# A change to a kernel

A Trainium2 kernel in raw Bass. Each change is traced through the code before it is run; then its result is given, and at the end why.

## The inputs

From the reference program:

~~~python
kernel_name = 'mk_cond_seq_d2_seqx_r2_c563f6'
~~~

The reference program's inputs, by name, type and shape:

~~~text
x: float32 [8, 512, 512]
cond_2048: float32 [8, 1024]
mask_BxSx1_fk1: float32 [8, 512, 1]
mask_BxS_ff1: float32 [8, 512]
L0_cond_ln_w: float32 [512]
L0_cond_ln_b: float32 [512]
L0_cond_Wq: float32 [512, 512]
L0_cond_bq: float32 [512]
L0_cond_Wk: float32 [512, 512]
L0_cond_bk: float32 [512]
L0_cond_Wv: float32 [512, 512]
L0_cond_bv: float32 [512]
L0_cond_W_emb: float32 [1024, 1024]
L0_cond_b_emb: float32 [1024]
L0_cond_ln2_w: float32 [512]
L0_cond_ln2_b: float32 [512]
L0_cond_W_out: float32 [512, 512]
L0_cond_b_out: float32 [512]
L1_cond_norm_w: float32 [512]
L1_cond_norm_b: float32 [512]
L1_cond_q_w: float32 [512, 512]
L1_cond_q_b: float32 [512]
L1_cond_k_w: float32 [512, 512]
L1_cond_k_b: float32 [512]
L1_cond_v_w: float32 [512, 512]
L1_cond_v_b: float32 [512]
L1_cond_emb_w: float32 [1024, 1024]
L1_cond_emb_b: float32 [1024]
L1_cond_sb_norm_w: float32 [512]
L1_cond_sb_norm_b: float32 [512]
L1_cond_out_w: float32 [512, 512]
L1_cond_out_b: float32 [512]
~~~

## The kernel

This version passes the check below. Parts that the changes do not touch are left out, as marked.

~~~python
from contextlib import ExitStack
import concourse.bass as bass
from concourse import mybir
ALU = mybir.AluOpType
ACT = mybir.ActivationFunctionType
AX = mybir.AxisListType
F32 = mybir.dt.float32
FR = mybir.dt.float32r
B, T, D, TE = 8, 512, 512, 1024
NT = T // 128
NC = D // 128
EPS = 1e-5
NEG = 1000000.0
H0, H1 = 8, 16
NG = 4
RM, RX, RE = 96, 98, 100
class Counter:
    def __init__(self, handle):
        self.h, self.n = handle, 0
    def add(self, k):
        self.n += k
        return (self, self.n)
class Queues:
    def __init__(self, nc, ctx):
        self.nc, self.ctx, self.sems = nc, ctx, {}
        self.q = {e: [] for e in ("pe", "act", "dve", "pool", "sp")}
        self.seen = {e: {} for e in self.q}
    def sem(self, name):
        if name not in self.sems:
            self.sems[name] = Counter(self.ctx.enter_context(self.nc.semaphore("s_" + name)))
        return self.sems[name]
    def put(self, eng, fn, waits=(), sig=None):
        need = []
        for w in flat(waits):
            if self.seen[eng].get(w[0], 0) < w[1]:
                self.seen[eng][w[0]] = w[1]
                need.append(w)
        s = self.sem(sig) if sig else None
        step = 16 if eng == "sp" else 1
        self.q[eng].append((fn, need, s, step))
        return s.add(step) if s else None
    def run(self, eng, e):
        for fn, need, s, step in self.q[eng]:
            for c, v in need:
                e.wait_ge(c.h, v)
            ins = fn(e)
            if s:
                ins.then_inc(s.h, step)
def flat(ws):
    for w in ws:
        if w is None:
            continue
        if isinstance(w, tuple):
            yield w
        else:
            yield from flat(w)
def raw32(ap):
    return ap.bitcast(F32) if ap.dtype == FR else ap
class Ring:
    def __init__(self, bufs):
        self.bufs = bufs
        self.free = [(i, []) for i in range(len(bufs))]
    def take(self):
        assert self.free, "taken again before its readers were queued"
        i, w = self.free.pop(0)
        return i, self.bufs[i], w
    def release(self, i, *ticks):
        self.free.append((i, list(ticks)))
def interleave(*gens):
    live = [[g, (b - a) / total, a] for g, total, a, b in gens if g is not None]
    while live:
        it = min(live, key=lambda x: x[2])
        try:
            it[2] += next(it[0]) * it[1]
        except StopIteration:
            live.remove(it)
def chain(*gens):
    for g in gens:
        if g is not None:
            yield from g
def cond_two_layers(nc, A, out):
    ctx = ExitStack()
    with ctx:
        Q = Queues(nc, ctx)
        put = Q.put
        def sb(name, shape, dt=F32, c=ctx):
            return c.enter_context(nc.sbuf_tensor(name, shape, dt))
        md = nc.dram_tensor("mask_scratch", [2, B, T], F32, kind="Internal").ap()
        qkd = nc.dram_tensor("stack_scratch", [2, 2, 2, 128, T], F32, kind="Internal").ap()
        x1d = nc.dram_tensor("x1_scratch", [B, T, D], F32, kind="Internal").ap()
# ... lines 91 to 95 left out
        yb = sb("yb", [128, NT, D])
        sTh = sb("sTh", [128, NC, T], FR)
        sTl = sb("sTl", [128, NC, T], FR)
        tb = sb("tb", [128, D])
        ub = sb("ub", [128, D])
        vt = Ring([sb("vt0", [128, D]), sb("vt1", [128, D])])
        wr = Ring([sb(f"wr{i}", [128, D]) for i in range(4)])
        bvB = sb("bvB", [128, D])
        boB = sb("boB", [128, D])
        ident = sb("ident", [128, 128])
        ones = sb("ones", [128, 32])
# ... lines 107 to 109 left out
        bkc = sb("bkc", [128, NC])
        mk = sb("mk", [128, B, NT])
        mod = sb("mod", [128, 2, NC, B])
        cT = sb("cT", [128, 8, B])
# ... lines 114 to 122 left out
        ET = sb("ET", [128, NC, T], c=c0)
# ... lines 124 to 146 left out
        vf = sb("vf", [128, NT, D], c=c1)
        Pb = Ring([sb(f"Pb{i}", [128, 4, T], c=c1) for i in range(3)])
        rd = sb("rd", [128, NT, NG, 4], c=c1)
        sel = sb("sel", [128, 36], c=c1)
# ... lines 151 to 153 left out
        ps = [ctx.enter_context(nc.psum_tensor(f"ps{i}", [128, 512], F32)) for i in range(8)]
# ... lines 155 to 159 left out
        PV, DEN = ps[6], ps[7]
        t_c = put("pool", lambda e: e.memset(ones[:], 1.0), sig="ones")
        t_c0 = put("pool", lambda e: e.memset(ident[:], 0.0), sig="const")
        t_id = put("pool", lambda e: e.affine_select(out=ident[:], in_=ident[:], compare_op=ALU.not_equal,
                                                     fill=1.0, base=0, pattern=[[-1, 128]],
                                                     channel_multiplier=1), [t_c0], sig="const")
        t_mh = put("pool", lambda e: e.memset(mhalf[:], -0.5), sig="const")
        def load(name, dst, src, waits=()):
            dst, src = raw32(dst), raw32(src)
            return put("sp", lambda e: e.dma_start(dst, src), waits, sig=name)
        t_mk = load("l_mk", mk[:], A["mk"])
        t_cT = load("l_cT", cT[:], A["cT"])
        t = put("act", lambda e: e.activation(cS[:], cT[:], ACT.Tanh, scale=0.5), [t_cT], "c_tanh")
        t2 = put("dve", lambda e: e.tensor_scalar(cU[:], cT[:], 0.5, None, ALU.mult), [t_cT], "c_half")
        t_cS = put("dve", lambda e: e.scalar_tensor_tensor(out=cS[:], in0=cS[:], scalar=1.0, in1=cU[:],
                                                           op0=ALU.add, op1=ALU.mult), [t, t2], "c_silu")
        state = {"mod": [], "lnb": [], "cols": [], "bv": [], "bo": [], "bq": [], "bk": [], "w": {},
                 "lnb_use": []}
# ... lines 178 to 180 left out
        def prep_cols(L):
            t = load(f"l_cols{L}", cols[:, 0:16], A[f"cols{L}"], [state["cols"]])
            i, lb, lw = vt.take()
            for c in range(NC):
                tl = put("dve", lambda e, c=c: e.tensor_scalar(lb[:, c * 128:(c + 1) * 128], ident[:], 0.0,
                                                               cols[:, 4 + c:5 + c], ALU.mult, ALU.add),
                         [t, t_id, lw], "lnb_b")
            state["cols_in"], state["lnb_in"] = t, tl
            state["lnb"] = [i, lb]
            state["cols"], state["lnb_use"] = [tl], []
        def prep_cols_end():
            vt.release(state["lnb"][0], *state["lnb_use"])
        def prep_w(L, n, bk=None):
# ... lines 194 to 196 left out
            for kt_ in range(NC):
# ... lines 198 to 203 left out
                tl = put("dve", lambda e, a=lo, h=hi, r=raw, s=sc: e.scalar_tensor_tensor(
                    out=a, in0=r[:], scalar=s, in1=h.bitcast(F32), op0=ALU.mult, op1=ALU.subtract),
                    [tr, th, state["cols_in"], wfree[n]], "w_lo")
                if fold:
# ... lines 208 to 217 left out
            if not fold:
                tb_ = load(f"l_bo", boB[:], A[f"bo{L}"].partition_broadcast(128), [state["bo"]])
                state["bo_in"], state["bo"] = tb_, []
                return
            state["lnb_use"] += [tm]
            dst = bvB if n == "v" else bqB
            if n == "v" or (n == "q" and L == 0):
                tb_ = load(f"l_b{n}", dst[:], A[f"b{n}{L}"].partition_broadcast(128), [state["b" + n]])
                ta = put("dve", lambda e, d=dst, b_=bank: e.tensor_tensor(d[:], b_[:], d[:], ALU.add),
                         [tb_, tm], "b_row")
                bk.release(i, ta)
                state["b" + n + "_in"], state["b" + n] = ta, []
            else:
                col = bqc if n == "q" else bkc
                j, raw, rw = wr.take()
                tb_ = load(f"l_w{j}", raw[:], A[f"b{n}{L}"].partition_broadcast(128), rw)
                ta = put("dve", lambda e, r=raw, b_=bank: e.tensor_tensor(r[:], b_[:], r[:], ALU.add),
                         [tb_, tm], "b_row")
                bk.release(i, ta)
                for c in range(NC):
                    td = put("dve", lambda e, r=raw, c=c: e.tensor_tensor(
                        r[:, c * 128:(c + 1) * 128], r[:, c * 128:(c + 1) * 128], ident[:], ALU.mult),
                        [ta, t_id], "b_diag")
                tc = put("dve", lambda e, r=raw, k=col: e.tensor_reduce(
                    k[:], r[:].rearrange("p (c n) -> p c n", c=NC), AX.X, ALU.add),
                    [td, state["b" + n]], "b_col")
                wr.release(j, tc)
                state["b" + n + "_in"], state["b" + n] = tc, []
            yield 1.0
        def prep_mod(L, bk=None):
            bk = bk or work
            for half in range(2):
# ... lines 250 to 258 left out
                tb_ = load(f"l_w{j}", raw[0:B, :], A[f"be{L}"][half * 512:(half + 1) * 512].partition_broadcast(B), rw)
                ta = put("dve", lambda e, r=raw, b_=bank: e.tensor_tensor(r[0:B, :], b_[0:B, :], r[0:B, :], ALU.add),
                         [tb_, tm], "e_row")
                bk.release(i, ta)
# ... lines 263 to 269 left out
                if half == 0:
                    t1 = put("dve", lambda e, s=src: e.tensor_scalar(mod[:, 0], s, 1.0, 0.5, ALU.add, ALU.mult),
                             [tt, state["mod"]], "e_mod")
                    bk.release(i, t1)
                else:
                    for c in range(NC):
                        t2 = put("dve", lambda e, c=c, s=src: e.tensor_scalar(
                            mod[:, 1, c, :], s[:, c, :], 0.5, None, ALU.mult), [tt, state["mod"]], "e_mod")
                    bk.release(i, t2)
                    for c in range(NC):
                        t3 = put("dve", lambda e, c=c: e.scalar_tensor_tensor(
                            out=mod[:, 1, c, :], in0=mod[:, 0, c, :], scalar=cols[:, 12 + c:13 + c],
                            in1=mod[:, 1, c, :], op0=ALU.mult, op1=ALU.add), [t1, t2, state["cols_in"]], "e_mod")
                    for c in range(NC):
                        t3 = put("dve", lambda e, c=c: e.tensor_scalar(
                            mod[:, 0, c, :], mod[:, 0, c, :], cols[:, 8 + c:9 + c], None, ALU.mult),
                            [t3, state["cols_in"]], "e_mod")
                    state["mod_in"], state["mod"] = t3, []
# ... lines 288 to 291 left out
        def norm(src, dst, tin, tfree, nm_):
# ... lines 293 to 296 left out
            for t in range(NT):
                tg = put("dve", lambda e, t=t: e.bn_aggr(mv[:, p, t, :], st[:, p, t, :]),
                         [(ta[0], ta[1] - NT + 1 + t), lnfree[p]], "ln_mv")
            tv = put("dve", lambda e: e.tensor_scalar(ve[:, p, :], mv[:, p, :, 1], EPS, None, ALU.add), [tg], "ln_ve")
            tr = put("pool", lambda e: e.tensor_tensor(rs[:, p, :], ve[:, p, :], mhalf[:], ALU.pow), [tv, t_mh], "ln_rs")
            tn = put("dve", lambda e: e.scalar_tensor_tensor(out=nm[:, p, :], in0=mv[:, p, :, 0], scalar=-1.0,
                                                             in1=rs[:, p, :], op0=ALU.mult, op1=ALU.mult),
                     [tr, tg], "ln_nm")
            res = []
            for t in range(NT):
                res.append(put("pool", lambda e, t=t: e.tensor_scalar(
                    dst[:, t, :], src[:, t, :], rs[:, p, t:t + 1], nm[:, p, t:t + 1], ALU.mult, ALU.add),
                    [tn, tr, tfree], nm_))
            lnfree[p] = [res[-1]]
            return res
        def turn(bank, srcs, waits, name):
            for t, s in enumerate(srcs):
                r = put("pe", lambda e, t=t, s=s: e.transpose(bank[:, t * 128:(t + 1) * 128], s, ident[:]),
                        [waits, t_id], name)
            return r
        def product(bank, lh, ll, rh, rl, waits, name, kw=None):
            for k in range(NC):
                def f(e, k=k):
                    e.matmul(bank[:], lh(k), rh(k), start=(k == 0), stop=False)
                    e.matmul(bank[:], lh(k), rl(k), start=False, stop=False)
                    return e.matmul(bank[:], ll(k), rh(k), start=False, stop=(k == NC - 1))
                r = put("pe", f, [waits, kw[k]] if kw else waits, name)
                yield r
        xs = {"free": [], "T": None}
        def xbuf(L, b):
            return xin if L == 0 or b % 2 == 0 else vf
        def load_x(L, b, waits):
            src = A["x"] if L == 0 else x1d
            xs["in", L, b] = load(f"l_x{b % 2}", xbuf(L, b)[:],
                                  src[b].rearrange("(t p) d -> p t d", p=128), waits)
        def norm_x(L, b):
            buf = xbuf(L, b)
            xs["n", L, b] = norm(buf, buf, [xs["in", L, b]] * NT, [], "xn")
        def turn_x(L, b):
            buf = xbuf(L, b)
            xt = []
            for c in range(NC):
                i, bank, bw = work.take()
                tt = turn(bank, [buf[:, t, c * 128:(c + 1) * 128] for t in range(NT)], [xs["n", L, b], bw], "xn_tr")
                th = put("act", lambda e, c=c, b_=bank: e.copy(xTh[:, c, :], b_[:]), [tt, xs["free"]], "xT_hi")
                tl = put("dve", lambda e, c=c, b_=bank: e.tensor_tensor(
                    xTl[:, c, :], b_[:], xTh[:, c, :].bitcast(F32), ALU.subtract), [tt, th, xs["free"]], "xT_lo")
                work.release(i, th, tl)
                xt.append([th, tl])
                yield 0.8
            xs["turned", L, b] = [tt]
            xs["T"] = xt
            if L == 0 and b + 1 < B:
                load_x(0, b + 1, [tt])
        def channel_major(n, g):
            return (lambda k: Wh[n][:, k, g * 128:(g + 1) * 128], lambda k: Wl[n][:, k, g * 128:(g + 1) * 128],
                    lambda k: xTh[:, k, :], lambda k: xTl[:, k, :])
        def token_major(n, t):
            return (lambda k: xTh[:, k, t * 128:(t + 1) * 128], lambda k: xTl[:, k, t * 128:(t + 1) * 128],
                    lambda k: Wh[n][:, k, :], lambda k: Wl[n][:, k, :])
        ys = {}
        def norm_y(L, b, ty):
            ys["n"] = norm(yb, yb, ty, [], "yn")
        def silu_y(L, b):
            bk = aux2 if L == 0 else work
            ys["T"] = []
            xsrc = A["x"] if L == 0 else x1d
            for t in range(NT):
                j, xt, xw = wr.take()
                ys["x", t] = (j, xt, load(f"l_w{j}", xt[:], xsrc[b, t * 128:(t + 1) * 128, :], xw))
            for c in range(NC):
                i, bank, bw = bk.take()
                tt = turn(bank, [yb[:, t, c * 128:(c + 1) * 128] for t in range(NT)], [ys["n"], bw], "yn_tr")
                ta = put("act", lambda e, c=c, b_=bank: e.activation(
                    tb[:], b_[:], ACT.Tanh, scale=mod[:, 0, c, b:b + 1], bias=mod[:, 1, c, b:b + 1]),
                    [tt, state["mod_in"], yfree["t"]], "y_tanh")
                tu = put("dve", lambda e, c=c, b_=bank: e.tensor_scalar(
                    ub[:], b_[:], mod[:, 0, c, b:b + 1], mod[:, 1, c, b:b + 1], ALU.mult, ALU.add),
                    [tt, ta, state["mod_in"], yfree["s"]], "y_u")
                bk.release(i, ta, tu)
                tsf = put("dve", lambda e: e.scalar_tensor_tensor(out=ub[:], in0=tb[:], scalar=1.0, in1=ub[:],
                                                                 op0=ALU.add, op1=ALU.mult), [ta, tu], "y_s")
                yfree["t"] = [tsf]
                tsh = put("pool", lambda e, c=c: e.tensor_scalar(sTh[:, c, :], ub[:], 1.0, 0.0, ALU.mult, ALU.add),
                          [tsf, yfree["sT"]], "s_hi")
                tsl = put("pool", lambda e, c=c: e.tensor_tensor(sTl[:, c, :], ub[:], sTh[:, c, :].bitcast(F32),
                                                                 ALU.subtract), [tsf, tsh, yfree["sT"]], "s_lo")
                yfree["s"] = [tsl]
                ys["T"].append([tsh, tsl])
                yield 0.8
            yfree["yb"] = [tt]
            state["mod"] = [ta, tu]
        def out_y(L, b, tiles):
            bk = aux2 if L == 0 else work
            for t in tiles:
                j, xt, tx = ys["x", t]
                tx = put("pool", lambda e, x=xt: e.tensor_tensor(x[:], x[:], boB[:], ALU.add),
                         [tx, state["bo_in"]], "xb")
                i, bank, bw = bk.take()
                for tm in product(bank, lambda k, t=t: sTh[:, k, t * 128:(t + 1) * 128],
                                  lambda k, t=t: sTl[:, k, t * 128:(t + 1) * 128],
                                  lambda k: Wh["o"][:, k, :], lambda k: Wl["o"][:, k, :],
                                  [state["w"]["o"], bw], "o_mm", ys["T"]):
                    yield 0.65
                to = put("dve", lambda e, x=xt, b_=bank: e.tensor_tensor(x[:], b_[:], x[:], ALU.add), [tm, tx], "o_add")
                bk.release(i, to)
                dst = x1d if L == 0 else out
                tst = load(f"st{j}", dst[b, t * 128:(t + 1) * 128, :], xt[:], [to])
                wr.release(j, tst)
                stored.setdefault((L, b), []).append(tst)
            state["bo"] = [tx]
            yfree["sT"] = [tm]
            wfree["o"] = [tm]
        f0 = {"ET": [], "E": [], "v": [], "eq": [], "A": [], "qs": {0: [], 1: []}, "ks": {0: [], 1: []}}
        za = put("dve", lambda e: e.memset(Ah[:].bitcast(F32), 0.0), sig="a_set")
        zb = put("dve", lambda e: e.memset(Al[:].bitcast(F32), 0.0), sig="a_set")
        put("dve", lambda e: e.memset(Ah[0:64, :, 128:129].bitcast(F32), 1.0), [za], sig="a_set")
        t_as = put("dve", lambda e: e.memset(Ah[64:128, :, 129:130].bitcast(F32), 1.0), [za], sig="a_set")
        r0 = {}
        def k0(b):
            p = b % 2
            im, mrow_, mw = mB.take()
            tm_ = load("l_mB", mrow_[:], A["m0"][b].partition_broadcast(128), mw)
            tmb = put("dve", lambda e, m=mrow_: e.tensor_scalar(m[:], m[:], 1.0, NEG, ALU.subtract, ALU.mult), [tm_], "mB")
            for g in range(NC):
                i, bank, bw = work.take()
                for tm in product(bank, *channel_major("k", g), [state["w"]["k"], bw], "k_mm", xs["T"]):
                    yield 0.65
                j, kb, kw = vt.take()
                tk = put("dve", lambda e, k=kb, b_=bank, m=mrow_, g=g: e.tensor_tensor_reduce(
                    k[:], b_[:], m[:], 1.0, -3.0e38, ALU.add, ALU.max, kmx[:, p, g:g + 1]),
                    [tm, tmb, kw, f0["ks"][p]], "k_max")
                work.release(i, tk)
                t1 = put("dve", lambda e, g=g: e.tensor_tensor(kmb[:, p, g:g + 1], kmx[:, p, g:g + 1],
                                                               bkc[:, g:g + 1], ALU.add), [tk, state["bk_in"]], "k_mb")
                t1 = put("dve", lambda e, g=g: e.tensor_tensor(knb[:, p, g:g + 1], bkc[:, g:g + 1],
                                                               kmb[:, p, g:g + 1], ALU.subtract), [t1], "k_mb")
                te = put("act", lambda e, k=kb, g=g: e.activation(ET[:, g, :], k[:], ACT.Exp,
                                                                  bias=knb[:, p, g:g + 1],
                                                                  accum_out=ksm[:, p, g:g + 1]),
                         [tk, t1, f0["ET"], f0["ks"][p]], "k_exp")
                vt.release(j, te)
            mB.release(im, tk)
            wfree["k"] = [tm]
            state["bk"] = [t1]
            r0["ET", b] = [te]
            r0["krc", b] = put("dve", lambda e: e.reciprocal(krc[:, p, :], ksm[:, p, :]), [te, f0["ks"][p]], "k_rc")
        def v0(b):
            for t in range(NT):
                i, bank, bw = work.take()
                for tm in product(bank, *token_major("v", t), [state["w"]["v"], bw], "v_mm", xs["T"]):
                    yield 0.65
                j, vb, vw = vt.take()
                ta = put("dve", lambda e, v=vb, b_=bank: e.tensor_tensor(v[:], b_[:], bvB[:], ALU.add),
                         [tm, state["bv_in"], vw], "v_add")
                work.release(i, ta)
                th = put("act", lambda e, v=vb, t=t: e.activation(vh[:, t, :], v[:], ACT.Identity,
                                                                  scale=mk[:, b, t:t + 1]), [ta, t_mk, f0["v"]], "v_hi")
                tl = put("dve", lambda e, v=vb, t=t: e.scalar_tensor_tensor(
                    out=vl[:, t, :], in0=v[:], scalar=mk[:, b, t:t + 1], in1=vh[:, t, :].bitcast(F32),
                    op0=ALU.mult, op1=ALU.subtract), [ta, th, f0["v"]], "v_lo")
                vt.release(j, th, tl)
            wfree["v"] = [tm]
            state["bv"] = [ta]
            r0["v", b] = [th, tl]
        def q0(b):
            for t in range(NT):
# ... lines 464 to 466 left out
                j, qb, qw = vt.take()
                ta = put("dve", lambda e, v=qb, b_=bank: e.tensor_tensor(v[:], b_[:], bqB[:], ALU.add),
                         [tm, state["bq_in"], qw], "q_add")
                work.release(i, ta)
                v3 = qb[:].rearrange("p (h d) -> p h d", h=H0)
                tx = put("dve", lambda e, v=v3, t=t: e.tensor_reduce(qmx[:, t % 2, :], v, AX.X, ALU.max),
                         [ta, f0["qs"][t % 2]], "q_max")
                tsb = put("pool", lambda e, v=v3, t=t: e.tensor_tensor(
                    v, v, qmx[:, t % 2, :].unsqueeze(2).to_broadcast([128, H0, 64]), ALU.subtract), [tx], "q_sub")
                f0["qs"][t % 2] = [tsb]
                te = put("act", lambda e, v=qb, t=t: e.activation(eq[:, t, :], v[:], ACT.Exp), [tsb, f0["eq"]], "q_exp")
                vt.release(j, te)
            wfree["q"] = [tm]
# ... lines 480 to 482 left out
        def turn_e0(b):
            for t in range(NT):
                i, bank, bw = aux.take()
                tt = turn(bank, [ET[:, g, t * 128:(t + 1) * 128] for g in range(NC)], [r0["ET", b], bw], "E_tr")
                th = put("act", lambda e, t=t, b_=bank: e.copy(Eh[:, t, :], b_[:]), [tt, f0["E"]], "E_hi")
                tl = put("dve", lambda e, t=t, b_=bank: e.tensor_tensor(
                    El[:, t, :], b_[:], Eh[:, t, :].bitcast(F32), ALU.subtract), [tt, th, f0["E"]], "E_lo")
                aux.release(i, th, tl)
                yield 0.8
            f0["ET"] = [tt]
            r0["E", b] = [th, tl]
        def state0(b):
            p = b % 2
            i, bank, bw = aux.take()
            for g in range(NC):
                def f(e, g=g, b_=bank):
                    n = slice(g * 128, (g + 1) * 128)
                    for t in range(NT):
                        e.matmul(b_[:, n], Eh[:, t, n], vh[:, t, n], start=(t == 0), stop=False)
                        e.matmul(b_[:, n], Eh[:, t, n], vl[:, t, n], start=False, stop=False)
                        r = e.matmul(b_[:, n], El[:, t, n], vh[:, t, n], start=False, stop=(t == NT - 1))
                    return r
                ta = put("pe", f, [r0["E", b], r0["v", b], bw], "att")
                yield 0.65
# ... lines 507 to 509 left out
            for h in range(2):
                r_ = slice(64 * h, 64 * h + 64)
                tf = put("dve", lambda e, r_=r_, h=h, b3=b3: e.tensor_tensor(
                    Af[r_], b3[r_, :, 64 * h:64 * h + 64],
                    krc[r_, p, :].unsqueeze(2).to_broadcast([64, NC, 64]), ALU.mult),
                    [ta, r0["krc", b], f0["A"]], "A_sc")
                tz.append(tf)
                th2 = put("act", lambda e, r_=r_, h=h: e.copy(Ah[r_, :, 64 * h:64 * h + 64], Af[r_]),
                          [tf, f0["A"], t_as], "A_hi")
                tl2 = put("dve", lambda e, r_=r_, h=h: e.tensor_tensor(
# ... lines 520 to 525 left out
        def y0(b):
            held = None
            for g in range(NC + 1):
                nxt = None
                if g < NC:
# ... lines 531 to 533 left out
                    jl, al, wl_ = ql.take()
                    th = put("act", lambda e, a=ah, b_=bank: e.copy(a[:], b_[:]), [tt, wh_], "qT_hi")
                    tl = put("dve", lambda e, a=al, h=ah, b_=bank: e.tensor_tensor(
                        a[:], b_[:], h[:].bitcast(F32), ALU.subtract), [tt, th, wl_], "qT_lo")
# ... lines 538 to 540 left out
                if held is not None:
                    hg, jh, ah, jl, al, th, tl = held
                    for half in range(2):
                        i, bank, bw = aux2.take()
                        def f(e, half=half, g=hg, b_=bank, ah=ah, al=al):
                            for u in range(2):
                                t = 2 * half + u
                                n, o = slice(t * 128, (t + 1) * 128), b_[:, u * 130:(u + 1) * 130]
                                e.matmul(o, ah[:, n], Ah[:, g, :], start=True, stop=False)
                                e.matmul(o, ah[:, n], Al[:, g, :], start=False, stop=False)
                                r = e.matmul(o, al[:, n], Ah[:, g, :], start=False, stop=True)
                            return r
                        tm = put("pe", f, [th, tl, r0["A", b], bw], "y_mm")
                        y3 = bank[:, 0:260].rearrange("p (u n) -> p u n", u=2)
# ... lines 555 to 558 left out
                        ty = put("dve", lambda e, o4=o4, y3=y3: e.tensor_tensor(
                            o4.rearrange("p u (h d) -> p u h d", h=2),
                            y3[:, :, 0:128].rearrange("p u (h d) -> p u h d", h=2),
                            yrc[:].rearrange("p (u h) -> p u h", u=2).unsqueeze(3).to_broadcast([128, 2, 2, 64]),
                            ALU.mult), [tr, yfree["yb"]], "y_sc")
                        aux2.release(i, ty)
                        f0["yrc"] = [ty]
                        yield 0.45
                    qh.release(jh, tm)
                    ql.release(jl, tm)
                held = nxt
            f0["eq"] = [tt]
            f0["A"] = [tm]
            r0["y", b] = [ty] * NT
        s1 = {"stack": {0: [], 1: []}, "qsg": [], "ksg": [], "v": [], "Ps": [], "yT": [], "dT": [], "nx": {0: [], 1: []},
              "mr": [], "rd": [], "nxd": [], "pv": [], "den": []}
        r1 = {}
        mf = {}
        def begin1(after):
            im, mt_, mw = vt.take()
            mrow, mrh, mrl = mt_[0:B, :], sg["q"][0:B, 0, :], sg["q"][0:B, 1, :]
            tm_ = load("l_mr", mrow, A["m1"], mw)
            t1 = put("dve", lambda e: e.tensor_scalar(mrow, mrow, 1.0, NEG, ALU.subtract, ALU.mult), [tm_], "mr")
            t2 = put("act", lambda e: e.copy(mrh, mrow), [t1, after], "mr_hi")
            t3 = put("dve", lambda e: e.tensor_tensor(mrl, mrow, mrh.bitcast(F32), ALU.subtract),
                     [t1, t2, after], "mr_lo")
            mf["m"] = [load("l_mrs0", md[0], mrh, [t2]), load("l_mrs1", md[1], mrl, [t3])]
            s1["qsg"] = mf["m"]
            vt.release(im, t2, t3)
            for i in range(2):
                ta = put("dve", lambda e, i=i: e.memset(Qs[i][RM:RM + 32].bitcast(F32), 1.0), after, "st_set")
                tb_ = put("dve", lambda e, i=i: e.memset(Ks[i][RM:RM + 32].bitcast(F32), 1.0), after, "st_set")
                s1["stack"][i] = [ta, tb_]
            mf["after"] = after
        def v1(b, tiles=range(NT)):
            for t in tiles:
                i, bank, bw = work.take()
                for tm in product(bank, *token_major("v", t), [state["w"]["v"], bw], "v_mm", xs["T"]):
                    yield 0.65
                j, vb, vw = vt.take()
                ta = put("dve", lambda e, v=vb, b_=bank: e.tensor_tensor(v[:], b_[:], bvB[:], ALU.add),
                         [tm, state["bv_in"], vw], "v_add")
                work.release(i, ta)
                tv = put("pool", lambda e, v=vb, t=t: e.tensor_scalar(
                    xbuf(1, b)[:, t, :], v[:], mk[:, b, t:t + 1], 1.0, ALU.mult, ALU.mult),
                    [ta, t_mk1, xs["turned", 1, b], mf["after"]], "v_out")
                vt.release(j, tv)
            wfree["v"] = [tm]
            r1["v", b] = [tv]
        def qk1(b, g):
            par = (4 * b + g) % 2
            for n in "qk":
                col = bqc if n == "q" else bkc
                i, bank, bw = work.take()
                for tm in product(bank, *channel_major(n, g), [state["w"][n], bw], n + "_mm", xs["T"]):
                    yield 0.65
                hi, lo = sg[n][:, 0, :], sg[n][:, 1, :]
                th = put("act", lambda e, a=hi, b_=bank, c=col: e.activation(
                    a, b_[:], ACT.Identity, bias=c[:, g:g + 1]),
                    [tm, s1[n + "sg"], mf["after"], state["b" + n + "_in"]], n + "_hi")
                tl = put("dve", lambda e, a=lo, h=hi, b_=bank, c=col: e.scalar_tensor_tensor(
                    out=a, in0=b_[:], scalar=c[:, g:g + 1], in1=h.bitcast(F32),
                    op0=ALU.add, op1=ALU.subtract), [tm, th, s1[n + "sg"], mf["after"]], n + "_lo")
                work.release(i, th, tl)
                ts = load(f"stq_{n}{par}", qkd[par, "qk".index(n)].rearrange("s p n -> p s n"), sg[n][:],
                          [th, tl, r1.get(("ld", n, par))])
                s1[n + "sg"] = [ts]
                r1[n, b, g] = ts
            if g == NG - 1:
                xs["free"] = [tm]
        def stack1(b, g):
            par = (4 * b + g) % 2
            free = [s1["stack"][par], mf["after"]]
            r1["stack", b, g] = []
            for n, S, rows in (("q", Qs[par], (0, 0, 1)), ("k", Ks[par], (0, 1, 0))):
                for r, p in enumerate(rows):
                    td = load(f"stk{n}{par}", S[32 * r:32 * r + 32, :, :],
                              qkd[par, "qk".index(n), p].rearrange("(j r) n -> r j n", r=32),
                              [r1[n, b, g], free])
                r1["ld", n, par] = [td]
                r1["stack", b, g].append(td)
            if g < 2:
                td = load(f"stm{par}", Ks[par][RM:RM + 2, :, :],
                          md[:, b, :].unsqueeze(1).to_broadcast([2, 4, T]), [mf["m"], free])
                r1["stack", b, g].append(td)
        def max1(b, g):
            par = (4 * b + g) % 2
            for j in range(4):
                for t in range(NT):
                    i, bank, bw = sbank.take()
                    tm = put("pe", lambda e, j=j, t=t, b_=bank: e.matmul(
                        b_[:], Qs[par][0:RX, j, t * 128:(t + 1) * 128], Ks[par][0:RX, j, :], start=True, stop=True),
                        [r1["stack", b, g], bw], "S")
                    tx = put("dve", lambda e, j=j, t=t, b_=bank: e.tensor_reduce(
                        nx[:, par, j * NT + t:j * NT + t + 1], b_[:], AX.X, ALU.max, negate=True),
                        [tm, s1["nx"][par], mf["after"]], "S_max")
                    sbank.release(i, tx)
                    yield 0.216
            i, bank, bw = sbank.take()
            tt = put("pe", lambda e, b_=bank: e.transpose(b_[0:16, 0:128], nx[:, par, :], ident[:]), [tx, bw], "nx_tr")
            th = put("act", lambda e, b_=bank: e.copy(nxh[:], b_[0:16, 0:128]), [tt, s1["nxd"]], "nx_hi")
            tl = put("dve", lambda e, b_=bank: e.tensor_tensor(
                nxl[:], b_[0:16, 0:128], nxh[:].bitcast(F32), ALU.subtract),
                [tt, th, s1["nxd"]], "nx_lo")
            sbank.release(i, th, tl)
            s1["nx"][par] = [tt]
            for r, src in ((RX, nxh), (RX + 1, nxl)):
                td = load(f"nxd{par}", Qs[par][r:r + 1, :, :].rearrange("p j (t n) -> p (j t) n", t=NT),
                          src[:], [th, tl, tm])
            s1["nxd"] = [td]
            r1["nx", b, g] = [td]
        def att1(b, g, after_st):
            par = (4 * b + g) % 2
            prev = None
            def pv(m, pb, te):
                def f(e, m=m, pb=pb):
                    for j in range(4):
                        h = 4 * g + j
                        r = e.matmul(PV[32 * j:32 * j + 32, :], xbuf(1, b)[:, m, h * 32:(h + 1) * 32], pb[:, j, :],
                                     start=(m == 0), stop=(m == NT - 1))
                    return r
                return put("pe", f, [te, r1["v", b], s1["pv"]], "PV")
            tps = None
            for m in range(NT + 1):
                if m < NT:
                    ip, pb, pw = Pb.take()
                    te = []
                    for j in range(4):
                        i, bank, bw = tbank.take()
                        tm = put("pe", lambda e, j=j, m=m, b_=bank: e.matmul(
                            b_[:], Ks[par][0:RE, j, m * 128:(m + 1) * 128], Qs[par][0:RE, j, :], start=True, stop=True),
                            [r1["nx", b, g], bw], "ST")
                        te.append(put("act", lambda e, j=j, b_=bank, pb=pb: e.activation(
                            pb[:, j, :], b_[:], ACT.Exp), [tm, pw, mf["after"]], "P"))
                        tbank.release(i, te[-1])
                        yield 0.216
                    if m == NT - 1:
                        s1["stack"][par] = [tm]
                        if after_st is not None:
                            after_st()
                if prev is not None:
                    pm, pip, ppb, pte = prev
                    tpv = pv(pm, ppb, pte)
                    yield 1.1
                    if pm == 0:
                        ik, pk, tk = pip, ppb, tpv
                    else:
                        eng = "dve" if pm == 1 else "pool"
                        for j in range(4):
                            tps = put(eng, lambda e, j=j, a=pk, c=ppb: e.tensor_tensor(
                                a[:, j, :], a[:, j, :], c[:, j, :], ALU.add), [pte, tk, tps], f"Ps_{eng}")
                        Pb.release(pip, tpv, tps)
                if m < NT:
                    prev = (m, ip, pb, te)
            iy, yT, yw = vt.take()
            tcy = put("act", lambda e: e.copy(yT[:], PV[:]), [tpv, yw], "yT")
            if g == NG - 1 and b + 2 < B:
                load_x(1, b + 2, [tpv, stored[0, b + 2]])
            r1["tail", b, g] = (iy, yT, tcy, tps, ik, pk)
        def tail1(b, g):
            iy, yT, tcy, tps, ik, pk = r1["tail", b, g]
            ta = turn(PV, [yT[:, t * 128:(t + 1) * 128] for t in range(NT)], [tcy], "y1_tr")
            vt.release(iy, ta)
            ty = put("act", lambda e: e.copy(yb[:, :, g * 128:(g + 1) * 128],
                                             PV[:].rearrange("p (t n) -> p t n", t=NT)), [ta, yfree["yb"]], "y1")
            s1["pv"] = [ty]
            yield 1.2
            def f(e):
                for j in range(4):
                    r = e.matmul(DEN[32 * j:32 * j + 32, :], sel[:, 4 - g:36 - g], pk[:, j, :],
                                 start=(g == 0), stop=(g == NG - 1))
                return r
            td = put("pe", f, [tps, s1["den"], t_sel], "den")
            Pb.release(ik, td)
            yield 1.1
            if g == NG - 1:
                idt, dT, dw = vt.take()
                tcd = put("act", lambda e: e.copy(dT[:], DEN[:]), [td, dw], "dT")
                yield 1.0
                tb_ = turn(DEN, [dT[:, t * 128:(t + 1) * 128] for t in range(NT)], [tcd], "d1_tr")
                vt.release(idt, tb_)
                tr = put("dve", lambda e: e.reciprocal(
                    rd[:].rearrange("p t g j -> p t j g"),
                    DEN[:].rearrange("p (t j l) -> p t j l", t=NT, j=4)[:, :, :, 0:4]),
                    [tb_, s1["rd"], mf["after"]], "rd")
                s1["den"] = [tr]
                ys_ = []
                for t in range(NT):
                    ys_.append(put("dve", lambda e, t=t: e.tensor_tensor(
                        yb[:, t, :].rearrange("p (h l) -> p h l", h=H1),
                        yb[:, t, :].rearrange("p (h l) -> p h l", h=H1),
                        rd[:, t, :, :].rearrange("p g j -> p (g j)").unsqueeze(2).to_broadcast([128, H1, 32]),
                        ALU.mult), [ty, tr], "y1_sc"))
                s1["rd"] = [ys_[-1]]
                norm_y(1, b, ys_)
                yield 0.8
        def run(*gs):
            for _ in chain(*gs):
                pass
# ... lines 758 to 761 left out
        for b in range(B):
# ... lines 763 to 776 left out
            interleave((out_y(0, b - 1, range(NT)) if past else None, 10.4, 0, 1),
                       (turn_x(0, b + 1) if b + 1 < B else None, 3.2, 0, 0.9))
        t_mk1 = load("l_mk1", mk[:], A["mk1"], [r0["v", B - 1]])
        load_x(1, 0, [stored[0, 0], xs["turned", 0, B - 1]])
        norm_x(1, 0)
# ... lines 782 to 785 left out
        after = list(flat([f0["A"], f0["E"], f0["v"], f0["eq"], f0["ET"], f0["yrc"], f0["ks"][0], f0["ks"][1],
                           r0["krc", B - 1], f0["Aw"], state["bq"], state["bk"]]))
        t_sel = put("pool", lambda e: e.memset(sel[:], 0.0), after, "sel")
        t_sel = put("pool", lambda e: e.memset(sel[:, 4:5], 1.0), [t_sel], "sel")
        begin1(after)
        load_x(1, 1, [stored[0, 1], after])
# ... lines 792 to 835 left out
        def _(e):
            Q.run("sp", e)
        @block.gpsimd
        def _(e):
            Q.run("pool", e)
        @block.scalar
        def _(e):
            Q.run("act", e)
        @block.vector
        def _(e):
            Q.run("dve", e)
        @block.tensor
        def _(e):
            Q.run("pe", e)
def kernel(**inputs):
# ... lines 851 to 855 left out
    def col(v):
        return v.reshape(NC, 128).T
    def mcol(m):
        return np.ascontiguousarray(m.reshape(B, NT, 128).transpose(2, 0, 1))
    P0, P1 = "L0_cond_", "L1_cond_"
    a = {
        "x": g["x"],
        "m0": g["mask_BxSx1_fk1"].reshape(B, T),
        "m1": g["mask_BxS_ff1"],
        "mk": mcol(g["mask_BxSx1_fk1"]),
        "mk1": mcol(g["mask_BxS_ff1"]),
        "cT": np.ascontiguousarray(g["cond_2048"].T.reshape(8, 128, B).transpose(1, 0, 2)),
# ... lines 868 to 878 left out
    for n, v in a.items():
        v = np.ascontiguousarray(v)
        arrays["in_" + n] = v
        aps[n] = nc.dram_tensor("in_" + n, v.shape, mb.dt.from_np(v.dtype), kind="ExternalInput").ap()
    out = nc.dram_tensor("out_0", (B, T, D), mb.dt.float32, kind="ExternalOutput").ap()
    cond_two_layers(nc, aps, out)
    r = run_bass_kernel_spmd(nc, [arrays], core_ids=[0])
    return r.results[0]["out_0"]
~~~

## The check

Each version is built for the chip and then run in the instruction-level simulator with its race detector on. The run must end, and the outputs must be finite and agree with the reference within bounds. A version can fail by a data race, a semaphore race, a deadlock, NaN or inf, wrong values, a read of memory that it has not written, or a refusal by the build. The simulator fills memory that was never written with NaN and refuses most reads of bytes that still belong to an earlier tile.

## Change 1, to the kernel above

~~~diff
--- before.py
+++ after.py
@@ -14,6 +14,7 @@
 H0, H1 = 8, 16
 NG = 4
 RM, RX, RE = 96, 98, 100
+ADD = (("dve",) * 4, ("pool",) * 4, ("pool", "dve", "pool", "dve"))
 class Counter:
     def __init__(self, handle):
         self.h, self.n = handle, 0
@@ -377,21 +378,23 @@
                 tsf = put("dve", lambda e: e.scalar_tensor_tensor(out=ub[:], in0=tb[:], scalar=1.0, in1=ub[:],
                                                                  op0=ALU.add, op1=ALU.mult), [ta, tu], "y_s")
                 yfree["t"] = [tsf]
-                tsh = put("pool", lambda e, c=c: e.tensor_scalar(sTh[:, c, :], ub[:], 1.0, 0.0, ALU.mult, ALU.add),
+                tsh = put("act", lambda e, c=c: e.copy(sTh[:, c, :], ub[:]),
                           [tsf, yfree["sT"]], "s_hi")
                 tsl = put("pool", lambda e, c=c: e.tensor_tensor(sTl[:, c, :], ub[:], sTh[:, c, :].bitcast(F32),
                                                                  ALU.subtract), [tsf, tsh, yfree["sT"]], "s_lo")
                 yfree["s"] = [tsl]
                 ys["T"].append([tsh, tsl])
                 yield 0.8
+                j, xt, tx = ys["x", c]
+                tx = put("pool", lambda e, x=xt: e.tensor_tensor(x[:], x[:], boB[:], ALU.add),
+                         [tx, state["bo_in"]], "xb")
+                ys["x", c] = (j, xt, tx)
             yfree["yb"] = [tt]
             state["mod"] = [ta, tu]
         def out_y(L, b, tiles):
             bk = aux2 if L == 0 else work
             for t in tiles:
                 j, xt, tx = ys["x", t]
-                tx = put("pool", lambda e, x=xt: e.tensor_tensor(x[:], x[:], boB[:], ALU.add),
-                         [tx, state["bo_in"]], "xb")
                 i, bank, bw = bk.take()
                 for tm in product(bank, lambda k, t=t: sTh[:, k, t * 128:(t + 1) * 128],
                                   lambda k, t=t: sTl[:, k, t * 128:(t + 1) * 128],
@@ -599,8 +602,8 @@
                 ta = put("dve", lambda e, v=vb, b_=bank: e.tensor_tensor(v[:], b_[:], bvB[:], ALU.add),
                          [tm, state["bv_in"], vw], "v_add")
                 work.release(i, ta)
-                tv = put("pool", lambda e, v=vb, t=t: e.tensor_scalar(
-                    xbuf(1, b)[:, t, :], v[:], mk[:, b, t:t + 1], 1.0, ALU.mult, ALU.mult),
+                tv = put("act", lambda e, v=vb, t=t: e.activation(
+                    xbuf(1, b)[:, t, :], v[:], ACT.Identity, scale=mk[:, b, t:t + 1]),
                     [ta, t_mk1, xs["turned", 1, b], mf["after"]], "v_out")
                 vt.release(j, tv)
             wfree["v"] = [tm]
@@ -678,7 +681,11 @@
                                      start=(m == 0), stop=(m == NT - 1))
                     return r
                 return put("pe", f, [te, r1["v", b], s1["pv"]], "PV")
-            tps = None
+            def add(j, m, acc, pb, pte, tk):
+                eng = ADD[m - 1][j]
+                return put(eng, lambda e: e.tensor_tensor(acc[:, j, :], acc[:, j, :], pb[:, j, :], ALU.add),
+                           [pte[j], tk[j]], f"Ps_{eng}")
+            tk = None
             for m in range(NT + 1):
                 if m < NT:
                     ip, pb, pw = Pb.take()
@@ -692,6 +699,10 @@
                             pb[:, j, :], b_[:], ACT.Exp), [tm, pw, mf["after"]], "P"))
                         tbank.release(i, te[-1])
                         yield 0.216
+                        if m >= 2:
+                            tk[j] = add(j, m - 1, pk, ppb, pte, tk)
+                    if m >= 2:
+                        Pb.release(pip, tpv, *tk)
                     if m == NT - 1:
                         s1["stack"][par] = [tm]
                         if after_st is not None:
@@ -701,20 +712,17 @@
                     tpv = pv(pm, ppb, pte)
                     yield 1.1
                     if pm == 0:
-                        ik, pk, tk = pip, ppb, tpv
-                    else:
-                        eng = "dve" if pm == 1 else "pool"
-                        for j in range(4):
-                            tps = put(eng, lambda e, j=j, a=pk, c=ppb: e.tensor_tensor(
-                                a[:, j, :], a[:, j, :], c[:, j, :], ALU.add), [pte, tk, tps], f"Ps_{eng}")
-                        Pb.release(pip, tpv, tps)
+                        ik, pk, tk = pip, ppb, [tpv] * 4
                 if m < NT:
                     prev = (m, ip, pb, te)
+            for j in range(4):
+                tk[j] = add(j, NT - 1, pk, ppb, pte, tk)
+            Pb.release(pip, tpv, *tk)
             iy, yT, yw = vt.take()
             tcy = put("act", lambda e: e.copy(yT[:], PV[:]), [tpv, yw], "yT")
             if g == NG - 1 and b + 2 < B:
                 load_x(1, b + 2, [tpv, stored[0, b + 2]])
-            r1["tail", b, g] = (iy, yT, tcy, tps, ik, pk)
+            r1["tail", b, g] = (iy, yT, tcy, tk, ik, pk)
         def tail1(b, g):
             iy, yT, tcy, tps, ik, pk = r1["tail", b, g]
             ta = turn(PV, [yT[:, t * 128:(t + 1) * 128] for t in range(NT)], [tcy], "y1_tr")
~~~

### Trace

1. The hunks in order.
- A table `ADD` is added: four "dve", four "pool", then "pool", "dve", "pool", "dve".
- `silu_y`: the `s_hi` write of `sTh` moves from Pool to ScalarE. The `xb` add of `boB` into the `wr` tile moves here from `out_y`, with the new tick stored back in `ys["x", c]`.
- `out_y`: that add is removed; `tx` now comes from `ys`.
- `v1`: `v_out` moves from Pool to ScalarE, as Identity with a scale pointer.
- `att1`: a helper `add`, with per-j ticks `tk[j]`.
- `att1`: adds are placed inside the score loop for `m >= 2`, followed by `Pb.release(pip, tpv, *tk)`.
- `att1`: the old adds after `pv` are gone; a last round of adds and a release follow the loop; the tail tuple carries the list `tk`. Buffers: `Pb0..2`, semaphores `Ps_dve`, `Ps_pool`, `P`, `PV`.

2. `s_hi`. The new line is `e.copy(sTh[:, c, :], ub[:])`, waiting on `tsf` and `yfree["sT"]`. Is `ub` protected against the next `y_u`? That one waits on `yfree["s"] = [tsl]`, and `tsl` waits on `tsh`, so the ScalarE read of `ub` ends first. An FR output from a ScalarE copy is also what `xT_hi` does. The semaphore `s_hi` has only ScalarE increments left. This closes.

3. The moved `xb`. `NC` and `NT` are both 4, so every tile t = 0..3 gets its add. It waits on the load tick and on `state["bo_in"]`; `o_add` waits on `tx`, which is now the Pool tick read from `ys`. `state["bo"] = [tx]` still names the last add among the tiles. Does `prep_w` for "o" always precede `silu_y`? The calling order in `cond_two_layers` is left out, so this remains open and carries no weight.

4. `v_out` on ScalarE. `activation(..., ACT.Identity, scale=mk[:, b, t:t + 1])` has the same form as `v_hi`. It waits on `ta`, `t_mk1`, `xs["turned", 1, b]` and `mf["after"]`. `PV` waits on `r1["v", b]`, a tick of the same semaphore, now incremented by ScalarE alone. The Trainium skill gives ScalarE a strict FIFO queue, so the last tick covers the earlier ones. This closes.

5. `att1`, first group, by hand. Call the Ring slots S0, S1, S2, all free.
- m = 0: takes S0 and queues Exp ticks te0. `prev` is None. At the end `prev = (0, S0, pb0, te0)`.
- m = 1: takes S1 and queues te1. The `m >= 2` lines are skipped. Then `pm, pip, ppb, pte = prev` gives pm = 0, pip = S0, ppb = pb0, pte = te0; `tpv` is PV of m = 0; `ik, pk, tk = pip, ppb, [tpv] * 4`, so pk is S0. `prev = (1, S1, pb1, te1)`.
- m = 2: takes S2. Inside the j loop `tk[j] = add(j, m - 1, pk, ppb, pte, tk)` runs.

Which tile is `ppb` there? The unpacking of `prev` stands below the j loop, and its last execution was in m = 1. So `ppb` is still pb0, the same tile as `pk`. The adds are S0 + S0 on VectorE, in place of S0 + S1.

6. The release at m = 2. `if m >= 2: Pb.release(pip, tpv, *tk)` uses pip = S0, with ticks PV(0) and the four `Ps_dve` ticks. That frees the accumulator slot, although `ik` still holds it for `tail1`. The free list is [S0]. Then `prev` is unpacked to m = 1: pip = S1, ppb = pb1, pte = te1, and PV(1) is queued. `prev = (2, S2, pb2, te2)`.

7. m = 3. `Pb.take()` pops S0, with `pw` equal to PV(0) and the four `Ps_dve` ticks. No assertion fires. For each j:
- ScalarE: `e.activation(pb[:, j, :], b_[:], ACT.Exp)` writes S0[:, j, :], waiting on `tm`, `pw` and `mf["after"]`.
- Pool (`ADD[1]` is all "pool"): `acc[:, j, :] + pb[:, j, :]` reads and writes S0[:, j, :] and reads S1, waiting on `[pte[j], tk[j]]`, that is te1[j] and the `Ps_dve` tick from m = 2.

Does anything order these two? The Exp waits only for the `Ps_dve` ticks and PE ticks; the Pool add is queued later and is not in `pw`. The Pool add waits for `P` up to te1[j], which is a lower value than the Exp of m = 3. Earlier Pool entries do not depend on te3[j] in the printed lines. Neither waits for the other, and both write the same bytes of S0. The Trainium skill says the engines run in parallel and synchronize only through semaphores. This is a data race, on every j of this first group.

8. The rest of the same group. S1 is released with `tpv` of m = 1. At the m = 3 unpack, pip = S2 and PV(2) is queued. At m = 4, `prev` gives ppb = S0 (m = 3); PV(3) reads S0 and waits on te3, while the Pool adds of step 7 write S0 without a wait on PV(3). After the loop the adds of round 3 are S0 + S0 on Pool and VectorE; they wait on te3[j] and `tk[j]` but not on PV(3), so they race with that read too. S0 is released again, S2 never is, and `tail1` releases S0 a third time.

9. Does the doubled release stop the build instead? Each group takes four and releases four (m = 2, m = 3, after the loop, `tail1`). After group 0 the list is [S1, S0], the same length as before the change, and the tail adds one more. The assertion in `take` only needs a nonempty list, and the yields are unchanged in number, so the take at m = 2 of the next group should find an entry. Every wait names an instruction already queued, so no cycle arises.

10. Semaphores: `Ps_dve` and `Ps_pool` each have one incrementing engine, so no counting fault appears. Operands of the adds are SBUF tiles, legal on Pool.

11. Weighing: the denominators would also be wrong, since tile 1 is replaced by a doubled tile 0 and tile 2 is never added. That appears only on comparing outputs. The unordered Exp write against the Pool add on the accumulator slot, at m = 3 of the first layer 1 group, comes earlier and holds on every schedule. The forecast is a data race reported by the detector, with wrong values as the next candidate.

Verdict before the run: it fails with a data race (chance of passing: 2 in 100).

### Result

The version failed with a data race.

~~~text
RaceCondition: Single-core race (core 0)
WRITE(Pb0) without proper synchronization with prior op WRITE(Pb0) which is Pool instruction #198, but this WRITE is only synchronized with Pool instructions through #193.
Prior Instruction I-1702 :  PL TensorTensor wait:S[s_Ps_dve]>=1 out=[dt.float32@Pb0_set:[[2048, 128], [1, 512]]] in=[dt.float32@Pb0_set:[[2048, 128], [1, 512]], dt.float32@Pb1_set:[[2048, 128], [1, 512]]] op=AluOpType.add  update:S[s_Ps_pool]++1
Current Instruction I-3324 : ACT Activation wait:S[s_Ps_dve]>=4 out=[dt.float32@Pb0_set:[[2048, 128], [1, 512]]] in=[dt.float32@ps4_set:[[512, 128], [1, 512]], 0, 1, 0] func=ActivationFunctionType.Exp  update:S[s_P]++1
~~~

## Trying a fix

Step 7 found it, from the stale `ppb` and early release in steps 5 and 6: I-1702 is Pool #198's m = 3 add into Pb0; I-3324 is the Exp, ordered after `s_Ps_dve` 4 and Pool only through #193. The add needs `prev`; the release must follow its PV.

~~~diff
--- before.py
+++ after.py
@@ -701,7 +701,5 @@
                         yield 0.216
                         if m >= 2:
-                            tk[j] = add(j, m - 1, pk, ppb, pte, tk)
-                    if m >= 2:
-                        Pb.release(pip, tpv, *tk)
+                            tk[j] = add(j, m - 1, pk, prev[2], prev[3], tk)
                     if m == NT - 1:
                         s1["stack"][par] = [tm]
@@ -714,4 +712,6 @@
                     if pm == 0:
                         ik, pk, tk = pip, ppb, [tpv] * 4
+                    elif m < NT:
+                        Pb.release(pip, tpv, *tk)
                 if m < NT:
                     prev = (m, ip, pb, te)
~~~

Tiles 1 and 2 are now added from `prev` and released after their own PV; tile 3 is added after the loop. Only `tail1` frees the accumulator. Each group takes four slots and releases four, at the same yields as before the change, so the ring should not run empty. A second fault could still hide in the moved `xb`, whose order against `prep_w` rests on left-out calls. That risk is small. Chance of passing: 89 in 100.

The patched version passed the check.

The run confirms that the patched version builds and passes the check; it was not run on a chip. The patch cures the fault and gives up only the new place of the release: the adds stay inside the score loop, and the release returns to its old place after the PV. Unpacking `prev` above the j loop could also supply the right tile, with the release still below. No run tested either hunk alone.

## Why change 1 failed

Through the Ring, the next taker of a slot waits only for the ticks given to `release`, so every use of the old tile, whether queued before or after the release, must be among those ticks or be ordered in another way before the next taker's writes; this follows from `take` and `release` in the code. Before the change the adds and the release stood below the unpack of `prev` and its PV, so `pip` and `ppb` named the tile just consumed.

A chip would be harmed: engines synchronize only through semaphores, and the denominators would be wrong on any timing, since the tile of m = 2 is never added (not run).

The trace in hindsight. The right cause was reached, and steps 5 to 7 decided it. The release counts of step 9 recount correctly: three in `att1` and one in `tail1`. One clause of step 11 is false: tile 1 is not replaced, since the Pool adds of m = 3 add it one round late, in the place of tile 2, as step 7 shows. That tile 2 is never added is true. The first result settles that the build accepts the kernel and that the race is met before any comparison. Step 3 left the calling order open because it is not printed; the patched version keeps that move of `xb` and passes. The wrong sums in the denominators and the unprotected PV(3) read of step 8 are absent from the patched version, where `prev[2]` names the right tile and the accumulator's slot is not taken again before `tail1` releases it.

To carry over. When work is moved within a software-pipelined loop, check which trip's values the carried names hold at the new place, and that each ring release names a slot that is done with rather than one still held.
